# A change to a kernel

A Trainium2 kernel in raw Bass. Each change is traced through the code before it is run; then its result is given, and at the end why.

## The inputs

From the reference program:

~~~python
kernel_name = 'mk_vit_tower_d1_tok_img256_r4_a9f777'
~~~

The reference program's inputs, by name, type and shape:

~~~text
x: float32 [16, 1, 128, 512]
L0_tok_W: float32 [64, 64]
L0_tok_b: float32 [64]
L0_tok_pos_embed: float32 [1, 1024, 64]
L0_attn_kln_weight: float32 [8, 1, 8]
L0_attn_kln_bias: float32 [8, 1, 8]
L0_attn_vln_weight: float32 [8, 1, 8]
L0_attn_vln_bias: float32 [8, 1, 8]
L0_ffn_gate_w: float32 [64, 16]
L0_ffn_gate_b: float32 [16]
L0_ffn_w1: float32 [16, 64, 128]
L0_ffn_b1: float32 [16, 128]
L0_ffn_w2: float32 [16, 128, 64]
L0_ffn_b2: float32 [16, 64]
L0_ffn_gamma: float32 [64]
L0_ffn_beta: float32 [64]
~~~

## The kernel

This version passes the check below. Parts that the changes do not touch are left out, as marked.

~~~python
from contextlib import ExitStack
import concourse.bass as bass
from concourse import mybir
F32 = mybir.dt.float32
U32 = mybir.dt.uint32
ALU = mybir.AluOpType
ACT = mybir.ActivationFunctionType
AX_X = mybir.AxisListType.X
P = 128
B = 16
N = 1024
T = N // P
C = 64
HEADS = 8
HD = C // HEADS
GROUPS = T * HEADS
NE = 16
FH = 128
UN = P // NE
CHUNKS = FH // UN
W = 512
TILES = N // W
TT = W // P
STEP = CHUNKS * TILES
BANKS = 7
GRING = STEP
RRING = 4
EPS = 1e-5
TURN = 8
POOL_SLOTS = (1, 3, 5)
def on_pool(g):
    return g % TURN in POOL_SLOTS
def pool_gated(g):
    return g // TURN * len(POOL_SLOTS) + sum(x <= g % TURN for x in POOL_SLOTS)
def dve_gated(g):
    return g + 1 - pool_gated(g)
def has(batch):
    return 0 <= batch < B
def tower(nc, patches, tok_w, pos, vectors, kv_weight, kv_bias, per_row, w1, w2, b2, fixed, out):
    with ExitStack() as ctx:
        def sb(name, shape, dt=F32):
            return ctx.enter_context(nc.sbuf_tensor(name, shape, dt))
        def sem(name):
            return ctx.enter_context(nc.semaphore(name))
        fixed_sb = sb("fixed_sb", [P, 2 * P + NE + T])
# ... lines 46 to 71 left out
        b2f = sb("b2f", [P, C])
# ... lines 73 to 121 left out
        wt2 = sb("wt2", [P, T])
        hit1 = sb("hit1", [P, T * NE])
        hit2 = sb("hit2", [P, T * NE])
        gat1 = sb("gat1", [P, T * NE])
        gat2 = sb("gat2", [P, T * NE])
        gates = sb("gates", [P, T * NE])
        spread = sb("spread", [P, N])
        gt = [sb(f"gt{i}", [P, N]) for i in range(2)]
        rl = [sb(f"rl{i}", [P, W]) for i in range(RRING)]
        hg = [sb(f"hg{i}", [P, W]) for i in range(GRING)]
        yt = sb("yt", [P, W])
        yc = sb("yc", [P, T * C])
        sq3 = sb("sq3", [P, T * C])
# ... lines 135 to 140 left out
        ps = [ctx.enter_context(nc.psum_tensor(f"ps{i}", [P, W], F32)) for i in range(BANKS)]
        py = ctx.enter_context(nc.psum_tensor("py", [P, W], F32))
        pos_in, embed_in, ffn_in = sem("pos_in"), sem("embed_in"), sem("ffn_in")
        wt_in, b1_in, w2_in, b2_in = sem("wt_in"), sem("b1_in"), sem("w2_in"), sem("b2_in")
# ... lines 145 to 158 left out
        ht_turned, ht_copied = sem("ht_turned"), sem("ht_copied")
# ... lines 160 to 168 left out
        logits_done, logit_ready, top_ready, topi_ready, topf_ready, gap_ready, egap_ready = (
            sem(x) for x in ("logits_done", "logit_ready", "top_ready", "topi_ready", "topf_ready",
                             "gap_ready", "egap_ready"))
        gden_ready, wt1_ready, wt2_ready, hits_ready, gats_ready, gates_ready = (
            sem(x) for x in ("gden_ready", "wt1_ready", "wt2_ready", "hits_ready", "gats_ready",
                             "gates_ready"))
        spread_ready = sem("spread_ready")
        g_turned, g_copied = sem("g_turned"), sem("g_copied")
        s_done, relu_done = sem("s_done"), sem("relu_done")
        gated_dve, gated_pool = sem("gated_dve"), sem("gated_pool")
        y_pairs, y_copied, f_done = (sem(x) for x in ("y_pairs", "y_copied", "f_done"))
        yc_ready, ss3_ready, std3_ready = (sem(x) for x in ("yc_ready", "ss3_ready", "std3_ready"))
        rstd3_ready, yn_ready, yg_ready, res_ready = (
            sem(x) for x in ("rstd3_ready", "yn_ready", "yg_ready", "res_ready"))
        def wait(eng, s, value):
            if value > 0:
                eng.wait_ge(s, value)
        def bank_of(g):
            return g % STEP % BANKS
        def tile_of(q):
            return slice(q % TILES * W, (q % TILES + 1) * W)
        def blocks(buf):
            return buf[:, :].rearrange("p (t c) -> p t c", t=T)
        def block_of(t):
            return slice(t * C, (t + 1) * C)
        def heads(buf):
            return buf[:, :].rearrange("p (g d) -> p g d", d=HD)
        def per_block(small, n=C):
            return small[:, :].unsqueeze(2).to_broadcast([P, T, n])
        def per_head(small):
            return small[:, :].unsqueeze(2).to_broadcast([P, GROUPS, HD])
        def over_blocks(row, n=C):
            return row[:, :].unsqueeze(1).to_broadcast([P, T, n])
        def pipeline(step):
            for s in range(B + 1):
                step(s, s % 2)
        block = ctx.enter_context(nc.Block())
        @block.sync
        def _(sp):
            def load(k, par):
                wait(sp, loaded, 16 * k)
                wait(sp, embedded, k - 1)
                sp.dma_start(xin[par][:, :], patches[k, :, :]).then_inc(loaded, 16)
            def store(k):
                wait(sp, stored, 16 * k)
                sp.wait_ge(res_ready, k + 1)
                sp.dma_start(out[k, :, :], res[:, :]).then_inc(stored, 16)
            load(0, 0)
            sp.dma_start(posb[:, :], pos[:, :]).then_inc(pos_in, 16)
            load(1, 1)
            sp.dma_start(kwv[:, :], kv_weight[:, :]).then_inc(embed_in, 16)
            sp.dma_start(kvaug[C:C + 1, :], kv_bias.unsqueeze(0)).then_inc(embed_in, 16)
            sp.dma_start(b1s[:, :], per_row[:, NE:NE + CHUNKS]).then_inc(b1_in, 16)
            sp.wait_ge(zero_ready, 2)
            for row in range(2):
                half = slice(row * C, (row + 1) * C)
                sp.dma_start(gw2[half, row * NE:(row + 1) * NE], per_row[half, 0:NE]).then_inc(ffn_in, 16)
            sp.dma_start(w2f[:, :], w2[:, :]).then_inc(w2_in, 16)
            load(2, 0)
            sp.dma_start(w1f[:, :], w1[:, :]).then_inc(ffn_in, 16)
            load(3, 1)
            def step(s, par):
                if has(s + 4):
                    load(s + 4, par)
                if has(s - 1):
                    store(s - 1)
            pipeline(step)
            sp.wait_ge(stored, 16 * B)
        @block.gpsimd
        def _(pool):
            nc.gpsimd.memset(b2f[:, :], 0.0).then_inc(zero_ready, 1)
            nc.gpsimd.memset(gw2[:, :], 0.0).then_inc(zero_ready, 1)
            nc.gpsimd.memset(naug[:, :, C:C + 1], 1.0).then_inc(ones_ready, 1)
            nc.gpsimd.memset(epsc[:, :], EPS).then_inc(ones_ready, 1)
            nc.gpsimd.memset(one8[:, :], 1.0).then_inc(one8_ready, 1)
            pool.wait_ge(zero_ready, 2)
            pool.dma_start(b2f[0:P:UN, :], b2[:, :]).then_inc(b2_in, 16)
            def center_tokens(k):
                pool.wait_ge(mean1_ready, k + 1)
                wait(pool, ht_turned, k)
                wait(pool, sqt_ready, k)
                nc.gpsimd.tensor_tensor(blocks(hcen), blocks(h[k % 3]), per_block(nmean1),
                                        ALU.add).then_inc(hcen_ready, 1)
            def add_attention(k):
                pool.wait_ge(osc_ready, k + 1)
                wait(pool, hb_ready, k)
                wait(pool, xn_ready, k)
                nc.gpsimd.tensor_tensor(h2[:, :], osc[:, :], h[k % 3][:, :], ALU.add).then_inc(h2_ready, 1)
            def exp_gap(k):
                pool.wait_ge(gap_ready, k + 1)
                wait(pool, wt2_ready, k)
                nc.gpsimd.tensor_tensor(egap[:, :], euler[:, :], gap[:, :], ALU.pow).then_inc(egap_ready, 1)
            def gate_sum(k):
                pool.wait_ge(egap_ready, k + 1)
                wait(pool, wt1_ready, k)
                nc.gpsimd.tensor_tensor(gden[:, :], egap[:, :], one8[:, :], ALU.add).then_inc(gden_ready, 1)
            def experts(buf):
                return buf[:, :].rearrange("p (t e) -> p t e", e=NE)
            def weigh_experts(k):
                pool.wait_ge(wt1_ready, k + 1)
                pool.wait_ge(hits_ready, k + 1)
                wait(pool, spread_ready, k)
                nc.gpsimd.tensor_tensor(wt2[:, :], egap[:, :], wt1[:, :], ALU.mult).then_inc(wt2_ready, 1)
                nc.gpsimd.tensor_tensor(experts(gat1), experts(hit1), per_block(wt1, NE),
                                        ALU.mult).then_inc(gats_ready, 1)
                pool.wait_ge(wt2_ready, k + 1)
                nc.gpsimd.tensor_tensor(experts(gat2), experts(hit2), per_block(wt2, NE),
                                        ALU.mult).then_inc(gats_ready, 1)
                pool.wait_ge(gats_ready, 2 * k + 2)
                nc.gpsimd.tensor_tensor(gates[:, :], gat1[:, :], gat2[:, :], ALU.add).then_inc(gates_ready, 1)
            def shift_again(k):
                pool.wait_ge(rstd2_ready, k + 1)
                pool.wait_ge(nmean2_ready, k + 1)
                wait(pool, xn_ready, k)
                nc.gpsimd.tensor_tensor(shift2[:, :], nmean2[:, :], rstd2[:, :],
                                        ALU.mult).then_inc(shift2_ready, 1)
            def add_beta(k):
                pool.wait_ge(h2_ready, k + 1)
                wait(pool, res_ready, k - 3)
                nc.gpsimd.tensor_tensor(blocks(hb[k % 4]), blocks(h2), over_blocks(bet),
                                        ALU.add).then_inc(hb_ready, 1)
            def times_gamma(k):
                pool.wait_ge(yn_ready, k + 1)
                wait(pool, res_ready, k)
                nc.gpsimd.tensor_tensor(blocks(yg), blocks(yn), over_blocks(gam),
                                        ALU.mult).then_inc(yg_ready, 1)
            def add_residual(k):
                pool.wait_ge(yg_ready, k + 1)
                wait(pool, stored, 16 * k)
                nc.gpsimd.tensor_tensor(res[:, :], yg[:, :], hb[k % 4][:, :], ALU.add).then_inc(res_ready, 1)
            def gate_chunk(s, par, q):
                g = STEP * s + q
                n = pool_gated(g)
                pool.wait_ge(relu_done, n)
                wait(pool, y_pairs, (g - GRING) // 2 + 1)
                pool.wait_ge(g_copied, 2 * s + 2)
                nc.gpsimd.tensor_tensor(hg[g % GRING][:, :], rl[n % RRING][:, :], gt[par][:, tile_of(q)],
                                        ALU.mult).then_inc(gated_pool, 1)
            def bias_products():
                pool.wait_ge(w2_in, 16)
                pool.wait_ge(b1_in, 16)
                nc.gpsimd.tensor_tensor(wb[:, :].rearrange("p (n c) -> p n c", c=C),
                                        w2f[:, :].rearrange("p (n c) -> p n c", c=C),
                                        b1s[:, :].unsqueeze(2).to_broadcast([P, CHUNKS, C]),
                                        ALU.mult).then_inc(products_ready, 1)
            center_tokens(0)
# ... lines 315 to 326 left out
            def step(s, par):
                if has(s):
                    for q in range(STEP):
                        if on_pool(q):
                            gate_chunk(s, par, q)
                if has(s + 2):
                    add_attention(s + 2)
                if has(s + 3):
                    center_tokens(s + 3)
                if has(s + 1):
                    exp_gap(s + 1)
                    gate_sum(s + 1)
                if has(s + 2):
                    shift_again(s + 2)
                if has(s + 1):
                    weigh_experts(s + 1)
                if has(s - 1):
                    times_gamma(s - 1)
                    add_residual(s - 1)
                if has(s + 2):
                    add_beta(s + 2)
            pipeline(step)
        @block.scalar
        def _(act):
            act.dma_start(wt[:, :], tok_w[:, :]).then_inc(wt_in, 16)
            act.dma_start(vectors_sb[:, :], vectors.unsqueeze(0).to_broadcast([P, 3 * C + NE])).then_inc(pos_in, 16)
            act.dma_start(fixed_sb[:, :], fixed[:, :]).then_inc(embed_in, 16)
            act.wait_ge(ones_ready, 2)
            nc.scalar.activation(warm[:, :], epsc[:, :], ACT.Sqrt)
            def square_heads(k):
                act.wait_ge(hc_ready, k + 1)
                wait(act, hss_ready, k)
                nc.scalar.activation(sq1[:, :], hc[k % 2][:, :], ACT.Square).then_inc(sq1_ready, 1)
            def square_tokens(k):
                act.wait_ge(hcen_ready, k + 1)
                wait(act, ss1_ready, k)
                nc.scalar.activation(sqt[:, :], hcen[:, :], ACT.Square).then_inc(sqt_ready, 1)
            def roots(k):
                act.wait_ge(ss1_ready, k + 1)
                wait(act, rstd1_ready, k)
                wait(act, den_ready, k)
                nc.scalar.activation(std1[:, :], ss1[:, :], ACT.Sqrt, bias=epsc[:, 0:1],
                                     scale=1.0 / C).then_inc(std1_ready, 1)
                act.wait_ge(hss_ready, k + 1)
                nc.scalar.activation(hstd[:, :], hss[:, :], ACT.Sqrt,
                                     scale=1.0 / (HD - 1)).then_inc(hstd_ready, 1)
            def copy_ht(k):
                act.wait_ge(ht_turned, k + 1)
                wait(act, attended, k)
                nc.scalar.activation(ht[:, :], ps[1][:, :], ACT.Copy).then_inc(ht_copied, 1)
            def copy_m(k):
                act.wait_ge(m_done, k + 1)
                nc.scalar.activation(maug[:, :], ps[5][0:C + 1, 0:C + 1], ACT.Copy).then_inc(m_copied, 1)
            def copy_t(k):
                act.wait_ge(t_done, k + 1)
                nc.scalar.activation(tm[:, :], ps[5][0:C + 1, 0:C], ACT.Copy).then_inc(t_copied, 1)
            def root_again(k):
                act.wait_ge(stats_ready, k + 1)
                wait(act, rstd2_ready, k)
                wait(act, shift2_ready, k)
                nc.scalar.activation(std2[:, :], stats2[:, :, 1], ACT.Sqrt,
                                     bias=epsc[:, 0:1]).then_inc(std2_ready, 1)
                nc.scalar.activation(nmean2[:, :], stats2[:, :, 0], ACT.Copy,
                                     scale=-1.0).then_inc(nmean2_ready, 1)
            def normalise_again(k):
                act.wait_ge(shift2_ready, k + 1)
                wait(act, yc_ready, k - 2)
                wait(act, x_turned, k - 2)
                for t in range(T):
                    last = nc.scalar.activation(xn[k % 3][:, block_of(t)], h2[:, block_of(t)], ACT.Identity,
                                                bias=shift2[:, t:t + 1], scale=rstd2[:, t:t + 1])
                last.then_inc(xn_ready, 1)
            def copy_x(k, par, bank=4):
                act.wait_ge(x_turned, k + 1)
                wait(act, s_done, STEP * (k - 1))
                nc.scalar.activation(xs[par][:, :], ps[bank][:, :], ACT.Copy).then_inc(xs_ready, 1)
            def spread_gates(k):
                act.wait_ge(gates_ready, k + 1)
                wait(act, g_turned, 2 * k)
                nc.scalar.activation(spread[:, :].rearrange("p (g u) -> p g u", u=UN),
                                     gates[:, :].unsqueeze(2).to_broadcast([P, T * NE, UN]),
                                     ACT.Copy).then_inc(spread_ready, 1)
            def copy_gates(k, par, half):
                act.wait_ge(g_turned, 2 * k + half + 1)
                wait(act, y_pairs, CHUNKS * (k - 1))
                nc.scalar.activation(gt[par][:, half * W:(half + 1) * W], ps[2 + half][:, :],
                                     ACT.Copy).then_inc(g_copied, 1)
            def copy_y(k):
                act.wait_ge(y_pairs, CHUNKS * (k + 1))
                wait(act, f_done, k)
                nc.scalar.activation(yt[:, :], py[:, :], ACT.Copy).then_inc(y_copied, 1)
            def square_last(k):
                act.wait_ge(yc_ready, k + 1)
                for t in range(T):
                    last = nc.scalar.activation(sq3[:, block_of(t)], yc[:, block_of(t)], ACT.Square,
                                                accum_out=ss3[:, t:t + 1])
                last.then_inc(ss3_ready, 1)
            def root_last(k):
                act.wait_ge(ss3_ready, k + 1)
                wait(act, rstd3_ready, k)
                nc.scalar.activation(std3[:, :], ss3[:, :], ACT.Sqrt, bias=epsc[:, 0:1],
                                     scale=1.0 / C).then_inc(std3_ready, 1)
            def scale_last(k):
                act.wait_ge(rstd3_ready, k + 1)
                wait(act, yg_ready, k)
                for t in range(T):
                    last = nc.scalar.activation(yn[:, block_of(t)], yc[:, block_of(t)], ACT.Copy,
                                                scale=rstd3[:, t:t + 1])
                last.then_inc(yn_ready, 1)
            def relu(s, q):
                g = STEP * s + q
                n = pool_gated(g)
                c = q // TILES
                act.wait_ge(s_done, g + 1)
                wait(act, gated_pool, n - RRING)
                nc.scalar.activation(rl[n % RRING][:, :], ps[bank_of(g)][:, :], ACT.Relu,
                                     bias=b1s[:, c:c + 1]).then_inc(relu_done, 1)
            def negate_b1():
                act.wait_ge(b1_in, 16)
                nc.scalar.activation(nb1[:, :], b1s[:, :], ACT.Copy, scale=-1.0).then_inc(nb1_ready, 1)
            def centre_out_weights():
                act.wait_ge(nmeans_ready, 1)
# ... lines 449 to 480 left out
            def step(s, par):
                if has(s):
                    for q in range(STEP):
                        if on_pool(q):
                            relu(s, q)
                if s == 0:
                    copy_x(1, 1, bank=1)
                if has(s + 3):
                    square_heads(s + 3)
                    square_tokens(s + 3)
                if has(s - 1):
                    square_last(s - 1)
                    root_last(s - 1)
                if has(s + 2):
                    root_again(s + 2)
                if has(s + 3):
                    roots(s + 3)
                if has(s + 2):
                    normalise_again(s + 2)
                if has(s + 1):
                    spread_gates(s + 1)
                if has(s - 1):
                    scale_last(s - 1)
                if has(s):
                    copy_y(s)
                if has(s + 3):
                    copy_m(s + 3)
                if has(s + 1):
                    copy_gates(s + 1, 1 - par, 0)
                    copy_gates(s + 1, 1 - par, 1)
                if has(s + 3):
                    copy_ht(s + 3)
                    copy_t(s + 3)
                if has(s + 2):
                    copy_x(s + 2, par)
            pipeline(step)
        @block.vector
        def _(dve):
            dve.wait_ge(pos_in, 2 * 16)
            nc.vector.tensor_tensor(blocks(posb), blocks(posb), over_blocks(tokb),
                                    ALU.add).then_inc(pos_ready, 1)
            dve.wait_ge(pos_ready, 1)
            def kv_diagonals():
# ... lines 524 to 529 left out
            def add_position(k, bank=6):
                dve.wait_ge(embedded, k + 1)
                wait(dve, h2_ready, k - 2)
                nc.vector.tensor_tensor(h[k % 3][:, :], ps[bank][:, :], posb[:, :], ALU.add).then_inc(h_ready, 1)
            def head_sums(k):
                dve.wait_ge(h_ready, k + 1)
                nc.vector.tensor_reduce(hsum[:, :], heads(h[k % 3]), AX_X, ALU.add).then_inc(sums_ready, 1)
            def token_sums(k):
                dve.wait_ge(sums_ready, k + 1)
                nc.vector.tensor_reduce(sum1[:, :], hsum[:, :].rearrange("p (t g) -> p t g", g=HEADS),
                                        AX_X, ALU.add).then_inc(sum1_ready, 1)
                nc.vector.tensor_scalar(hmean[:, :], hsum[:, :], 1.0 / HD, None,
                                        ALU.mult).then_inc(hmean_ready, 1)
            def token_mean(k):
                dve.wait_ge(sum1_ready, k + 1)
                wait(dve, hcen_ready, k)
                nc.vector.tensor_scalar(nmean1[:, :], sum1[:, :], -1.0 / C, None,
                                        ALU.mult).then_inc(mean1_ready, 1)
            def center_heads(k):
                dve.wait_ge(hmean_ready, k + 1)
                nc.vector.tensor_tensor(heads(hc[k % 2]), heads(h[k % 3]), per_head(hmean),
                                        ALU.subtract).then_inc(hc_ready, 1)
            def head_squares(k):
                dve.wait_ge(sq1_ready, k + 1)
                wait(dve, hstd_ready, k)
                nc.vector.tensor_reduce(hss[:, :], heads(sq1), AX_X, ALU.add).then_inc(hss_ready, 1)
            def token_squares(k):
                dve.wait_ge(sqt_ready, k + 1)
                wait(dve, std1_ready, k)
                nc.vector.tensor_reduce(ss1[:, :], blocks(sqt), AX_X, ALU.add).then_inc(ss1_ready, 1)
            def groups(buf):
                return buf[:, :].rearrange("p (t g) -> p t g", g=HEADS)
            def token_scale(k, par):
                dve.wait_ge(std1_ready, k + 1)
                nc.vector.reciprocal(rstd1[par][:, :], std1[:, :]).then_inc(rstd1_ready, 1)
            def head_denominators(k):
                dve.wait_ge(std1_ready, k + 1)
                dve.wait_ge(hstd_ready, k + 1)
                nc.vector.scalar_tensor_tensor(groups(den), per_block(std1, HEADS), EPS, groups(hstd),
                                               ALU.mult, ALU.add).then_inc(den_ready, 1)
            def invert_heads(k):
                dve.wait_ge(den_ready, k + 1)
                nc.vector.reciprocal(rden[:, :], den[:, :]).then_inc(rden_ready, 1)
            def normalise_heads(k):
                dve.wait_ge(rden_ready, k + 1)
                wait(dve, m_done, k)
                nc.vector.tensor_tensor(
                    naug[:, :, 0:C].rearrange("p t (g d) -> p t g d", d=HD),
                    hc[k % 2][:, :].rearrange("p (t g d) -> p t g d", g=HEADS, d=HD),
                    rden[:, :].rearrange("p (t g) -> p t g", g=HEADS).unsqueeze(3)
                    .to_broadcast([P, T, HEADS, HD]), ALU.mult).then_inc(n_ready, 1)
            def attention_matrix(k):
                dve.wait_ge(kv_done, k + 1)
# ... lines 583 to 586 left out
            def add_identity(k):
                dve.wait_ge(am0_ready, k + 1)
                wait(dve, attended, k)
                nc.vector.tensor_tensor(am[:, :], am0[:, :], eye[:, :], ALU.add).then_inc(am_ready, 1)
            def scale_attention(k, par):
                dve.wait_ge(attended, k + 1)
                wait(dve, h2_ready, k)
                nc.vector.tensor_tensor(blocks(osc), blocks(ps[6]), per_block(rstd1[par]),
                                        ALU.mult).then_inc(osc_ready, 1)
            def statistics(k, half):
                if half == 0:
                    dve.wait_ge(h2_ready, k + 1)
                for t in range(half * TT, half * TT + TT):
                    last = nc.vector.bn_stats(halves[:, t, :], h2[:, t * C:(t + 1) * C])
                last.then_inc(halves_ready, 1)
# ... lines 602 to 608 left out
            def scale_again(k):
                dve.wait_ge(std2_ready, k + 1)
                wait(dve, xn_ready, k)
                nc.vector.reciprocal(rstd2[:, :], std2[:, :]).then_inc(rstd2_ready, 1)
            def experts(buf):
                return buf[:, :].rearrange("p (t e) -> p t e", e=NE)
            def add_gate_bias(k):
                dve.wait_ge(logits_done, k + 1)
                nc.vector.tensor_tensor(experts(logit), ps[4][:, 0:T * NE].rearrange("p (t e) -> p t e", e=NE),
                                        over_blocks(gbias, NE), ALU.add).then_inc(logit_ready, 1)
            def top_values(k):
                dve.wait_ge(logit_ready, k + 1)
                for t in range(T):
                    last = nc.vector.max(top[:, t, :], logit[:, t * NE:(t + 1) * NE])
                last.then_inc(top_ready, 1)
            def top_gap(k):
                dve.wait_ge(top_ready, k + 1)
                wait(dve, egap_ready, k)
                nc.vector.tensor_tensor(gap[:, :], top[:, :, 1], top[:, :, 0],
                                        ALU.subtract).then_inc(gap_ready, 1)
            def top_places(k):
                dve.wait_ge(top_ready, k + 1)
                for t in range(T):
                    last = nc.vector.max_index(topi[:, t, :], top[:, t, :], logit[:, t * NE:(t + 1) * NE])
                last.then_inc(topi_ready, 1)
            def places_as_floats(k):
                dve.wait_ge(topi_ready, k + 1)
                nc.vector.tensor_copy(topf[:, :, :], topi[:, :, 0:2]).then_inc(topf_ready, 1)
            def mark_experts(k):
                dve.wait_ge(topf_ready, k + 1)
                wait(dve, gates_ready, k)
                for hit, n in ((hit1, 0), (hit2, 1)):
                    last = nc.vector.tensor_tensor(
                        hit[:, :].rearrange("p (t e) -> p t e", e=NE), over_blocks(expert_no, NE),
                        topf[:, :, n:n + 1].to_broadcast([P, T, NE]), ALU.is_equal)
                last.then_inc(hits_ready, 1)
            def first_weight(k):
                dve.wait_ge(gden_ready, k + 1)
                wait(dve, gats_ready, 2 * k)
                nc.vector.reciprocal(wt1[:, :], gden[:, :]).then_inc(wt1_ready, 1)
            def gate_chunk(s, par, q):
                g = STEP * s + q
                c = q // TILES
                dve.wait_ge(s_done, g + 1)
                wait(dve, y_pairs, (g - GRING) // 2 + 1)
                dve.wait_ge(g_copied, 2 * s + q % TILES + 1)
                if s == 0 and q == 0:
                    dve.wait_ge(nb1_ready, 1)
                nc.vector.scalar_tensor_tensor(hg[g % GRING][:, :], ps[bank_of(g)][:, :], nb1[:, c:c + 1],
                                               gt[par][:, tile_of(q)], ALU.max,
                                               ALU.mult).then_inc(gated_dve, 1)
            def by_chunk(buf):
                return buf[:, :].rearrange("p (n c) -> p n c", c=C)
            def out_weight_means():
                dve.wait_ge(w2_in, 16)
                nc.vector.tensor_reduce(w2m[:, :], by_chunk(w2f), AX_X, ALU.add).then_inc(means_ready, 1)
                dve.wait_ge(means_ready, 1)
                nc.vector.tensor_scalar(nw2m[:, :], w2m[:, :], -1.0 / C, None, ALU.mult).then_inc(nmeans_ready, 1)
            def out_bias():
                dve.wait_ge(products_ready, 1)
                dve.wait_ge(b2_in, 16)
                nc.vector.tensor_reduce(wbs[:, :], wb[:, :].rearrange("p (n c) -> p c n", c=C), AX_X,
                                        ALU.add).then_inc(bias_summed, 1)
                nc.vector.tensor_reduce(wbt[:, :], wb[:, :].rearrange("p (r m c) -> p c r m", m=TURN // TILES, c=C)
                                        [:, :, :, TURN // TILES - 1], AX_X, ALU.add).then_inc(bias_summed, 1)
                dve.wait_ge(bias_summed, 2)
                nc.vector.tensor_tensor(b2c[:, 0:C], wbs[:, :], b2f[:, :], ALU.add).then_inc(bias_added, 1)
                nc.vector.tensor_tensor(b2c[:, C:2 * C], wbt[:, :], b2f[:, :], ALU.add).then_inc(bias_added, 1)
                dve.wait_ge(bias_added, 2)
                nc.vector.tensor_reduce(b2m[:, :], b2c[:, :].rearrange("p (n c) -> p n c", c=C), AX_X,
                                        ALU.add).then_inc(bias_means, 1)
                dve.wait_ge(bias_means, 1)
                for n, row in enumerate((b2x, b2y)):
                    nc.vector.scalar_tensor_tensor(row[:, :], b2m[:, n:n + 1].to_broadcast([P, C]), -1.0 / C,
                                                   b2c[:, n * C:(n + 1) * C], ALU.mult,
                                                   ALU.add).then_inc(out_weights, 1)
            def add_ffn(k):
                dve.wait_ge(f_done, k + 1)
                dve.wait_ge(xn_ready, k + 1)
                wait(dve, yn_ready, k)
                nc.vector.tensor_tensor(yc[:, :], ps[1][:, :], xn[k % 3][:, :], ALU.add).then_inc(yc_ready, 1)
            def invert_last(k):
                dve.wait_ge(std3_ready, k + 1)
                nc.vector.reciprocal(rstd3[:, :], std3[:, :]).then_inc(rstd3_ready, 1)
# ... lines 693 to 748 left out
            def step(s, par):
                if has(s + 3):
                    add_position(s + 3)
                if has(s + 2):
                    attention_matrix(s + 2)
                    add_identity(s + 2)
                if has(s):
                    for q in range(STEP):
                        if not on_pool(q):
                            gate_chunk(s, par, q)
                if has(s + 1):
                    add_gate_bias(s + 1)
                if has(s + 2):
                    scale_attention(s + 2, par)
                if has(s + 3):
                    head_sums(s + 3)
                    token_sums(s + 3)
                    token_mean(s + 3)
                if has(s + 1):
                    top_values(s + 1)
                    top_gap(s + 1)
                if has(s + 3):
                    center_heads(s + 3)
                if has(s - 1):
                    add_ffn(s - 1)
                if has(s + 2):
                    statistics(s + 2, 0)
                    statistics(s + 2, 1)
                    aggregate(s + 2)
                if has(s + 3):
                    head_squares(s + 3)
                    token_squares(s + 3)
                if has(s + 2):
                    scale_again(s + 2)
                if has(s + 1):
                    top_places(s + 1)
                    places_as_floats(s + 1)
                    mark_experts(s + 1)
                    first_weight(s + 1)
                if s == 0:
                    out_bias()
                if has(s - 1):
                    invert_last(s - 1)
                if has(s + 3):
                    token_scale(s + 3, 1 - par)
                    head_denominators(s + 3)
                    invert_heads(s + 3)
                    normalise_heads(s + 3)
            pipeline(step)
        @block.tensor
        def _(pe):
# ... lines 800 to 805 left out
            def bank_after_slot(s, n):
                if has(s):
                    slot_read(STEP * s + n)
            def embed_patches(k, par, bank=6):
                pe.wait_ge(loaded, 16 * (k + 1))
                if bank == 6:
                    wait(pe, osc_ready, k - 1)
                    wait(pe, h_ready, k)
                for j in range(TT):
                    last = nc.tensor.matmul(ps[bank][:, j * P:(j + 1) * P], xin[par][:, j * P:(j + 1) * P],
                                            wt[:, :], start=True, stop=True)
                last.then_inc(embedded, 1)
            def turn_tokens(k):
                if k == 0:
                    pe.wait_ge(embed_in, 3 * 16)
                pe.wait_ge(hcen_ready, k + 1)
                wait(pe, yc_ready, k - 3)
                wait(pe, ht_copied, k)
                for j in range(TT):
                    last = nc.tensor.transpose(ps[1][:, j * P:(j + 1) * P], hcen[:, j * P:(j + 1) * P], eye[:, :])
                last.then_inc(ht_turned, 1)
            def gram(k):
                if k == 0:
                    pe.wait_ge(ones_ready, 2)
                pe.wait_ge(n_ready, k + 1)
                wait(pe, am0_ready, k)
                for t in range(T):
                    last = nc.tensor.matmul(ps[5][0:C + 1, 0:C + 1], naug[:, t, :], naug[:, t, :],
                                            start=(t == 0), stop=(t == T - 1))
                last.then_inc(m_done, 1)
            def times_v(k):
                if k == 0:
                    pe.wait_ge(kv_weights, 2)
                pe.wait_ge(m_copied, k + 1)
                nc.tensor.matmul(ps[5][0:C + 1, 0:C], maug[:, :], vaug[:, :], start=True,
                                 stop=True).then_inc(t_done, 1)
            def times_k(k):
                pe.wait_ge(t_copied, k + 1)
                nc.tensor.matmul(ps[5][:, 0:C], kaug[:, :], tm[:, :], start=True,
                                 stop=True).then_inc(kv_done, 1)
# ... lines 846 to 855 left out
            def turn_x(k, bank=4):
                pe.wait_ge(xn_ready, k + 1)
                if k == 0:
                    pe.wait_ge(h_ready, 2)
                elif bank == 4:
                    pe.wait_ge(logit_ready, k)
                else:
                    bank_after_slot(k - 1, 29)
                for j in range(TT):
                    last = nc.tensor.transpose(ps[bank][:, j * P:(j + 1) * P], xn[k % 3][:, j * P:(j + 1) * P], eye[:, :])
                last.then_inc(x_turned, 1)
# ... lines 867 to 874 left out
                last.then_inc(logits_done, 1)
            def turn_gates(k, half):
                pe.wait_ge(spread_ready, k + 1)
                if k == 0:
                    pe.wait_ge(h_ready, 3)
                for j in range(TT):
                    b = 2 * j + half
                    last = nc.tensor.transpose(ps[2 + half][:, j * P:(j + 1) * P],
                                               spread[:, b * P:(b + 1) * P], eye[:, :])
                last.then_inc(g_turned, 1)
            def small_read(s, n):
                if n == 1:
                    pe.wait_ge(ht_copied, min(s + 3, B))
                if n in (2, 3):
                    pe.wait_ge(g_copied, 2 * s + n - 1)
                if n == 4 and s == 0:
                    pe.wait_ge(logit_ready, 1)
                elif n == 4:
                    pe.wait_ge(xs_ready, min(s + 2, B))
                if n == 5:
                    pe.wait_ge(am0_ready, min(s + 3, B))
                if n == 6:
                    pe.wait_ge(h_ready, min(s + 4, B))
# ... lines 898 to 911 left out
            def combine(s, par, c):
                g = STEP * s + TILES * c
                pe.wait_ge(gated_dve, dve_gated(g + 1))
                pe.wait_ge(gated_pool, pool_gated(g + 1))
                if c == 0:
                    wait(pe, y_copied, s)
                    if s == 0:
                        pe.wait_ge(centred, 1)
                for tile in range(TILES):
                    last = nc.tensor.matmul(py[tile * C:(tile + 1) * C, :], w2s[:, c * C:(c + 1) * C],
                                            hg[(g + tile) % GRING][:, :], start=c == 0, stop=c == CHUNKS - 1,
                                            skip_group_check=True)
                if c == CHUNKS - 2:
                    if s == 0:
                        pe.wait_ge(out_weights, 2)
                    for tile in range(TILES):
                        last = nc.tensor.matmul(py[tile * C:(tile + 1) * C, :], (b2x, b2y)[tile][:, :],
                                                gt[par][:, tile * W:(tile + 1) * W], start=False, stop=False,
                                                skip_group_check=True)
                last.then_inc(y_pairs, 1)
            def tokens_again(k):
                pe.wait_ge(y_copied, k + 1)
# ... lines 934 to 960 left out
            def step(s, par):
                if has(s):
                    for q in range(STEP):
                        hidden(s, par, q)
                if s == 0:
                    turn_x(1, bank=1)
                    attention(2)
                    gate_logits(1, 1)
                else:
                    if has(s + 1):
                        gate_logits(s + 1, 1 - par)
                    if has(s + 2):
                        attention(s + 2)
                if has(s - 1):
                    tokens_again(s - 1)
                if has(s):
                    for c in range(CHUNKS):
                        combine(s, par, c)
                if has(s + 3):
                    gram(s + 3)
                if has(s + 1):
                    turn_gates(s + 1, 0)
                    turn_gates(s + 1, 1)
                if has(s + 3):
                    turn_tokens(s + 3)
                    times_v(s + 3)
                if has(s + 2):
                    turn_x(s + 2)
                if has(s + 4):
                    embed_patches(s + 4, par)
                if has(s + 3):
                    times_k(s + 3)
            pipeline(step)
def kernel(x, L0_tok_W, L0_tok_b, L0_tok_pos_embed, L0_attn_kln_weight, L0_attn_kln_bias,
           L0_attn_vln_weight, L0_attn_vln_bias, L0_ffn_gate_w, L0_ffn_gate_b, L0_ffn_w1, L0_ffn_b1,
           L0_ffn_w2, L0_ffn_b2, L0_ffn_gamma, L0_ffn_beta):
    import numpy as np
    import concourse.bacc as bacc
    from concourse.bass_utils import run_bass_kernel_spmd
    patches = np.asarray(x).reshape(B, 16, 8, 64, 8).transpose(0, 2, 4, 1, 3).reshape(B, C, P, TT, 2)
    w1 = np.asarray(L0_ffn_w1).reshape(NE, C, CHUNKS, UN).transpose(1, 2, 0, 3).reshape(C, CHUNKS * P)
    w2 = np.asarray(L0_ffn_w2).reshape(NE, CHUNKS, UN, C).transpose(0, 2, 1, 3).reshape(P, CHUNKS * C)
    b1 = np.asarray(L0_ffn_b1).reshape(NE, CHUNKS, UN).transpose(0, 2, 1).reshape(P, CHUNKS)
    k_w, v_w, k_b, v_b = (np.asarray(v).reshape(C) for v in (
        L0_attn_kln_weight, L0_attn_vln_weight, L0_attn_kln_bias, L0_attn_vln_bias))
    gate_w = np.asarray(L0_ffn_gate_w)
    tok_w = np.zeros((P, P), np.float32)
    tok_w[:C, :C] = tok_w[C:, C:] = np.asarray(L0_tok_W).T
    head = np.arange(P) // HD
    fixed = np.zeros((P, 2 * P + NE + T), np.float32)
    fixed[:, :P] = np.eye(P)
    fixed[:, P:2 * P] = (head[:, None] == head[None, :]).astype(np.float32) / np.float32(N)
# ... lines 1013 to 1027 left out
    nc = bacc.Bacc("TRN2", target_bir_lowering=False, num_devices=1)
    given, args = {}, []
    for name, a in arrays.items():
        a = np.ascontiguousarray(a)
        given[f"in_{name}"] = a
        args.append(nc.dram_tensor(f"in_{name}", a.shape, mybir.dt.from_np(a.dtype),
                                   kind="ExternalInput").ap())
    out = nc.dram_tensor("out", (B, P, T * C), F32, kind="ExternalOutput").ap()
    tower(nc, *args, out)
    r = run_bass_kernel_spmd(nc, [given], core_ids=[0])
    return r.results[0]["out"].reshape(B, N, C)
~~~

## The check

Each version is built for the chip and then run in the instruction-level simulator with its race detector on. The run must end, and the outputs must be finite and agree with the reference within bounds. A version can fail by a data race, a semaphore race, a deadlock, NaN or inf, wrong values, a read of memory that it has not written, or a refusal by the build. The simulator fills memory that was never written with NaN and refuses most reads of bytes that still belong to an earlier tile. The race detector takes semaphore waits and drains, with what follows from them, as order. Queue order serves between TensorE's matmuls and transposes, except in the row-tile case below; on another engine it does not order a compute instruction's write after an earlier compute instruction's read, whatever the distance. It also counts as data races, when nothing orders them, two engines on one PSUM bank and 32-partition quadrant, reads included; two matmuls from different row tiles of one tiling mode into one bank and quadrant; and two Pool instructions in which different Q7 cores both read or both write the same 16 partitions, the cores being counted from each operand's start partition. A wait on an engine's compute instruction covers its earlier compute instructions. Most reads of SBUF or PSUM bytes last written under another tensor's name are refused, padding included.

## Change 1, to the kernel above

~~~diff
--- before.py
+++ after.py
@@ -36,7 +36,7 @@
     return g + 1 - pool_gated(g)
 def has(batch):
     return 0 <= batch < B
-def tower(nc, patches, tok_w, pos, vectors, kv_weight, kv_bias, per_row, w1, w2, b2, fixed, out):
+def tower(nc, patches, tok_w, pos, vectors, kv_weight, kv_bias, per_row, w1, w2, b2, fixed, gates_turned, out):
     with ExitStack() as ctx:
         def sb(name, shape, dt=F32):
             return ctx.enter_context(nc.sbuf_tensor(name, shape, dt))
@@ -125,6 +125,7 @@
         gat1 = sb("gat1", [P, T * NE])
         gat2 = sb("gat2", [P, T * NE])
         gates = sb("gates", [P, T * NE])
+        gates32 = sb("gates32", [P, T * NE])
         spread = sb("spread", [P, N])
         gt = [sb(f"gt{i}", [P, N]) for i in range(2)]
         rl = [sb(f"rl{i}", [P, W]) for i in range(RRING)]
@@ -174,6 +175,7 @@
                              "gates_ready"))
         spread_ready = sem("spread_ready")
         g_turned, g_copied = sem("g_turned"), sem("g_copied")
+        gates32_ready, gates_out, gates_in = (sem(x) for x in ("gates32_ready", "gates_out", "gates_in"))
         s_done, relu_done = sem("s_done"), sem("relu_done")
         gated_dve, gated_pool = sem("gated_dve"), sem("gated_pool")
         y_pairs, y_copied, f_done = (sem(x) for x in ("y_pairs", "y_copied", "f_done"))
@@ -213,6 +215,18 @@
                 wait(sp, stored, 16 * k)
                 sp.wait_ge(res_ready, k + 1)
                 sp.dma_start(out[k, :, :], res[:, :]).then_inc(stored, 16)
+            def turn_gates_in_memory(k, par):
+                sp.wait_ge(gates32_ready, k)
+                wait(sp, gates_in, UN * 16 * (k - 1))
+                for a in range(P // 32):
+                    sp.dma_start(gates_turned[:, 32 * a:32 * (a + 1)].rearrange("(b i) j -> i b j", i=32),
+                                 gates32[32 * a:32 * (a + 1), :].rearrange("i (b j) -> i b j", j=32)
+                                 ).then_inc(gates_out, 16)
+                sp.wait_ge(gates_out, P // 32 * 16 * k)
+                wait(sp, y_pairs, CHUNKS * (k - 1))
+                for u in range(UN):
+                    sp.dma_start(gt[par][u * NE:(u + 1) * NE, :],
+                                 gates_turned.rearrange("(e t) j -> e (t j)", t=T)).then_inc(gates_in, 16)
             load(0, 0)
             sp.dma_start(posb[:, :], pos[:, :]).then_inc(pos_in, 16)
             load(1, 1)
@@ -230,6 +244,8 @@
             def step(s, par):
                 if has(s + 4):
                     load(s + 4, par)
+                if has(s + 1):
+                    turn_gates_in_memory(s + 1, 1 - par)
                 if has(s - 1):
                     store(s - 1)
             pipeline(step)
@@ -242,7 +258,7 @@
             nc.gpsimd.memset(epsc[:, :], EPS).then_inc(ones_ready, 1)
             nc.gpsimd.memset(one8[:, :], 1.0).then_inc(one8_ready, 1)
             pool.wait_ge(zero_ready, 2)
-            pool.dma_start(b2f[0:P:UN, :], b2[:, :]).then_inc(b2_in, 16)
+            pool.dma_start(b2f[0:NE, :], b2[:, :]).then_inc(b2_in, 16)
             def center_tokens(k):
                 pool.wait_ge(mean1_ready, k + 1)
                 wait(pool, ht_turned, k)
@@ -267,7 +283,9 @@
             def weigh_experts(k):
                 pool.wait_ge(wt1_ready, k + 1)
                 pool.wait_ge(hits_ready, k + 1)
-                wait(pool, spread_ready, k)
+                if k == 1:
+                    pool.wait_ge(spread_ready, 1)
+                wait(pool, gates32_ready, k - 1)
                 nc.gpsimd.tensor_tensor(wt2[:, :], egap[:, :], wt1[:, :], ALU.mult).then_inc(wt2_ready, 1)
                 nc.gpsimd.tensor_tensor(experts(gat1), experts(hit1), per_block(wt1, NE),
                                         ALU.mult).then_inc(gats_ready, 1)
@@ -275,7 +293,8 @@
                 nc.gpsimd.tensor_tensor(experts(gat2), experts(hit2), per_block(wt2, NE),
                                         ALU.mult).then_inc(gats_ready, 1)
                 pool.wait_ge(gats_ready, 2 * k + 2)
-                nc.gpsimd.tensor_tensor(gates[:, :], gat1[:, :], gat2[:, :], ALU.add).then_inc(gates_ready, 1)
+                nc.gpsimd.tensor_tensor(gates[:, :].rearrange("p (e t) -> p t e", t=T), experts(gat1), experts(gat2),
+                                        ALU.add).then_inc(gates_ready, 1)
             def shift_again(k):
                 pool.wait_ge(rstd2_ready, k + 1)
                 pool.wait_ge(nmean2_ready, k + 1)
@@ -301,7 +320,10 @@
                 n = pool_gated(g)
                 pool.wait_ge(relu_done, n)
                 wait(pool, y_pairs, (g - GRING) // 2 + 1)
-                pool.wait_ge(g_copied, 2 * s + 2)
+                if s == 0:
+                    pool.wait_ge(g_copied, 2)
+                else:
+                    pool.wait_ge(gates_in, UN * 16 * s)
                 nc.gpsimd.tensor_tensor(hg[g % GRING][:, :], rl[n % RRING][:, :], gt[par][:, tile_of(q)],
                                         ALU.mult).then_inc(gated_pool, 1)
             def bias_products():
@@ -331,15 +353,14 @@
                             gate_chunk(s, par, q)
                 if has(s + 2):
                     add_attention(s + 2)
-                if has(s + 3):
-                    center_tokens(s + 3)
                 if has(s + 1):
                     exp_gap(s + 1)
                     gate_sum(s + 1)
+                    weigh_experts(s + 1)
+                if has(s + 3):
+                    center_tokens(s + 3)
                 if has(s + 2):
                     shift_again(s + 2)
-                if has(s + 1):
-                    weigh_experts(s + 1)
                 if has(s - 1):
                     times_gamma(s - 1)
                     add_residual(s - 1)
@@ -403,9 +424,9 @@
             def spread_gates(k):
                 act.wait_ge(gates_ready, k + 1)
                 wait(act, g_turned, 2 * k)
-                nc.scalar.activation(spread[:, :].rearrange("p (g u) -> p g u", u=UN),
-                                     gates[:, :].unsqueeze(2).to_broadcast([P, T * NE, UN]),
-                                     ACT.Copy).then_inc(spread_ready, 1)
+                nc.scalar.activation(spread[:, :].rearrange("p (t u e) -> p t u e", u=UN, e=NE),
+                                     gates[:, :].rearrange("p (e t) -> p t e", t=T).unsqueeze(2)
+                                     .to_broadcast([P, T, UN, NE]), ACT.Copy).then_inc(spread_ready, 1)
             def copy_gates(k, par, half):
                 act.wait_ge(g_turned, 2 * k + half + 1)
                 wait(act, y_pairs, CHUNKS * (k - 1))
@@ -485,29 +506,24 @@
                             relu(s, q)
                 if s == 0:
                     copy_x(1, 1, bank=1)
-                if has(s + 3):
-                    square_heads(s + 3)
-                    square_tokens(s + 3)
                 if has(s - 1):
                     square_last(s - 1)
                     root_last(s - 1)
+                if has(s + 3):
+                    square_heads(s + 3)
+                    square_tokens(s + 3)
                 if has(s + 2):
                     root_again(s + 2)
                 if has(s + 3):
                     roots(s + 3)
                 if has(s + 2):
                     normalise_again(s + 2)
-                if has(s + 1):
-                    spread_gates(s + 1)
                 if has(s - 1):
                     scale_last(s - 1)
                 if has(s):
                     copy_y(s)
                 if has(s + 3):
                     copy_m(s + 3)
-                if has(s + 1):
-                    copy_gates(s + 1, 1 - par, 0)
-                    copy_gates(s + 1, 1 - par, 1)
                 if has(s + 3):
                     copy_ht(s + 3)
                     copy_t(s + 3)
@@ -646,12 +662,19 @@
                 dve.wait_ge(gden_ready, k + 1)
                 wait(dve, gats_ready, 2 * k)
                 nc.vector.reciprocal(wt1[:, :], gden[:, :]).then_inc(wt1_ready, 1)
+            def turn_gates_32(k):
+                dve.wait_ge(gates_ready, k + 1)
+                wait(dve, gates_out, P // 32 * 16 * (k - 1))
+                nc.vector.transpose(gates32[:, :], gates[:, :]).then_inc(gates32_ready, 1)
             def gate_chunk(s, par, q):
                 g = STEP * s + q
                 c = q // TILES
                 dve.wait_ge(s_done, g + 1)
                 wait(dve, y_pairs, (g - GRING) // 2 + 1)
-                dve.wait_ge(g_copied, 2 * s + q % TILES + 1)
+                if s == 0:
+                    dve.wait_ge(g_copied, q % TILES + 1)
+                else:
+                    dve.wait_ge(gates_in, UN * 16 * s)
                 if s == 0 and q == 0:
                     dve.wait_ge(nb1_ready, 1)
                 nc.vector.scalar_tensor_tensor(hg[g % GRING][:, :], ps[bank_of(g)][:, :], nb1[:, c:c + 1],
@@ -760,17 +783,24 @@
                     add_gate_bias(s + 1)
                 if has(s + 2):
                     scale_attention(s + 2, par)
+                if has(s + 1):
+                    top_values(s + 1)
+                    top_gap(s + 1)
+                    top_places(s + 1)
+                    places_as_floats(s + 1)
+                if has(s - 1):
+                    add_ffn(s - 1)
+                if has(s + 1):
+                    mark_experts(s + 1)
+                    first_weight(s + 1)
                 if has(s + 3):
                     head_sums(s + 3)
                     token_sums(s + 3)
                     token_mean(s + 3)
                 if has(s + 1):
-                    top_values(s + 1)
-                    top_gap(s + 1)
+                    turn_gates_32(s + 1)
                 if has(s + 3):
                     center_heads(s + 3)
-                if has(s - 1):
-                    add_ffn(s - 1)
                 if has(s + 2):
                     statistics(s + 2, 0)
                     statistics(s + 2, 1)
@@ -780,11 +810,6 @@
                     token_squares(s + 3)
                 if has(s + 2):
                     scale_again(s + 2)
-                if has(s + 1):
-                    top_places(s + 1)
-                    places_as_floats(s + 1)
-                    mark_experts(s + 1)
-                    first_weight(s + 1)
                 if s == 0:
                     out_bias()
                 if has(s - 1):
@@ -885,8 +910,8 @@
             def small_read(s, n):
                 if n == 1:
                     pe.wait_ge(ht_copied, min(s + 3, B))
-                if n in (2, 3):
-                    pe.wait_ge(g_copied, 2 * s + n - 1)
+                if n in (2, 3) and s == 0:
+                    pe.wait_ge(g_copied, n - 1)
                 if n == 4 and s == 0:
                     pe.wait_ge(logit_ready, 1)
                 elif n == 4:
@@ -976,18 +1001,15 @@
                 if has(s):
                     for c in range(CHUNKS):
                         combine(s, par, c)
+                if has(s + 4):
+                    embed_patches(s + 4, par)
                 if has(s + 3):
                     gram(s + 3)
-                if has(s + 1):
-                    turn_gates(s + 1, 0)
-                    turn_gates(s + 1, 1)
-                if has(s + 3):
                     turn_tokens(s + 3)
-                    times_v(s + 3)
                 if has(s + 2):
                     turn_x(s + 2)
-                if has(s + 4):
-                    embed_patches(s + 4, par)
+                if has(s + 3):
+                    times_v(s + 3)
                 if has(s + 3):
                     times_k(s + 3)
             pipeline(step)
@@ -998,9 +1020,9 @@
     import concourse.bacc as bacc
     from concourse.bass_utils import run_bass_kernel_spmd
     patches = np.asarray(x).reshape(B, 16, 8, 64, 8).transpose(0, 2, 4, 1, 3).reshape(B, C, P, TT, 2)
-    w1 = np.asarray(L0_ffn_w1).reshape(NE, C, CHUNKS, UN).transpose(1, 2, 0, 3).reshape(C, CHUNKS * P)
-    w2 = np.asarray(L0_ffn_w2).reshape(NE, CHUNKS, UN, C).transpose(0, 2, 1, 3).reshape(P, CHUNKS * C)
-    b1 = np.asarray(L0_ffn_b1).reshape(NE, CHUNKS, UN).transpose(0, 2, 1).reshape(P, CHUNKS)
+    w1 = np.asarray(L0_ffn_w1).reshape(NE, C, CHUNKS, UN).transpose(1, 2, 3, 0).reshape(C, CHUNKS * P)
+    w2 = np.asarray(L0_ffn_w2).reshape(NE, CHUNKS, UN, C).transpose(2, 0, 1, 3).reshape(P, CHUNKS * C)
+    b1 = np.asarray(L0_ffn_b1).reshape(NE, CHUNKS, UN).transpose(2, 0, 1).reshape(P, CHUNKS)
     k_w, v_w, k_b, v_b = (np.asarray(v).reshape(C) for v in (
         L0_attn_kln_weight, L0_attn_vln_weight, L0_attn_kln_bias, L0_attn_vln_bias))
     gate_w = np.asarray(L0_ffn_gate_w)
@@ -1032,7 +1054,8 @@
         given[f"in_{name}"] = a
         args.append(nc.dram_tensor(f"in_{name}", a.shape, mybir.dt.from_np(a.dtype),
                                    kind="ExternalInput").ap())
+    gates_turned = nc.dram_tensor("gates_turned", (T * NE, P), F32, kind="Internal").ap()
     out = nc.dram_tensor("out", (B, P, T * C), F32, kind="ExternalOutput").ap()
-    tower(nc, *args, out)
+    tower(nc, *args, gates_turned, out)
     r = run_bass_kernel_spmd(nc, [given], core_ids=[0])
     return r.results[0]["out"].reshape(B, N, C)
~~~

### Trace

1. The diff, in order.
- `tower` gains the DRAM operand `gates_turned`; SBUF gains `gates32` [128,128]; the semaphores `gates32_ready`, `gates_out`, `gates_in` are new.
- SP gains `turn_gates_in_memory`: `gates32` → `gates_turned` → `gt[par]`.
- `b2f` is filled at rows 0:16 instead of 0:P:8.
- Pool: `weigh_experts` changes its wait and runs earlier, `gates` is stored as (e t), and `gate_chunk` waits on `gates_in` for s≥1.
- ACT: `spread_gates` writes (t u e), both gate helpers leave the steps, and `square_last`/`root_last` move up.
- DVE: `turn_gates_32` is new, `gate_chunk` changes its wait, and the top-2 work and `add_ffn` move up.
- PE: `small_read` for banks 2 and 3 waits only at s=0, `turn_gates` leaves the steps, and embed, turn and times are reordered.
- Host: `w1`, `w2`, `b1` rows become u*16+e, and an Internal DRAM tensor [128,128] is added.

2. Constants: UN=8, CHUNKS=16, TILES=2, W=512, TT=4, STEP=32. `gates32` adds 512 bytes per partition, which is small.

3. Expert rows. `w1` goes to (C, CHUNKS, UN, NE), so column u*16+e. `w2` and `b1` go to (UN, NE, ...), the same row. `b2f[0:NE, :]` is the u=0 row of each expert and the rest is zeroed; `pool.wait_ge(zero_ready, 2)` orders the memset before the DMA. These agree with each other.

4. Semaphores of the new path. At k=1, `turn_gates_32(1)` brings `gates32_ready` to 1; SP waits 1, issues 4 DMAs and waits `gates_out` 64, then issues 8 DMAs, bringing `gates_in` to 128. Step 1 waits `UN * 16 * s` = 128. At k=8, SP waits `gates_in` 896, `gates_out` 512 and `y_pairs` 112. At k=15 it waits 1792, 960 and 224, and step 15 reads after 1920. Each wait is the full total of all DMAs issued so far, so no partial count can meet it. The Trainium skill's page on DMA says only the full increment means that the data landed, and these waits have that form.

5. Can `gt[par]` be overwritten too early? Batch k reuses the buffer of k-2, and `wait(sp, y_pairs, CHUNKS * (k - 1))` covers all combines of batch k-2, each of which waited `gated_dve` and `gated_pool`. `gates_turned` is rewritten only after `gates_in` 128*(k-1). `gates32` is rewritten only after `gates_out` 64*(k-1). `gates` of k=1 is written after `spread_ready` 1, and of k=2 after `gates32_ready` 1. No unordered pair here.

6. Do `gat1`, `hit1` and `topf` lose an order? `gates32_ready` k-1 follows `gates_ready` k, so the old `gat1` and `gat2` reads are done. `mark_experts` still waits `gates_ready` k. `places_as_floats(k)` rewrites `topf` after DVE waited in `turn_gates_32(k-1)` for `gates_ready` k, which Pool gives only after `hits_ready` k. For k=1, the `g_copied` wait of the step 0 chunks carries the same chain. Ordered.

7. PSUM after the PE reorder. `embed_patches(s+4)` writes bank 6 after `osc_ready` s+3 and `h_ready` s+4; `turn_tokens(s+3)` writes bank 1 after `yc_ready` s; `turn_x(s+2)` writes bank 4 after `logit_ready` s+2. Banks 2 and 3 now hold only hidden slots for s≥1; slots 30 and 31 of step s are read before `combine` c=15 passes its gated waits, ahead of the next hidden on the PE queue. `slot_read` and `hidden` are left out, but this order does not need them.

8. Is there a cycle in step s? DVE: scaling releases Pool's `add_attention`; `top_gap` releases `exp_gap` and `gate_sum`; `first_weight` releases `weigh_experts`; that releases `turn_gates_32`. `center_tokens` waits `mean1_ready`, issued by DVE before `turn_gates_32`. ACT's `square_last(s-1)` waits on `add_ffn(s-1)`, now earlier on DVE, which needs `f_done` from PE ahead of the combines. ACT's `copy_m`, `copy_ht`, `copy_t`, `copy_x` meet PE's gram, turn_tokens, turn_x, times_v: `copy_t` needs `times_v`, which needs `copy_m` and a `turn_x` whose `xn` ACT has already made. SP needs embed of the step before, then `res_ready` s. No cycle in the printed lines.

9. Operands. The DVE transpose is SBUF to SBUF with both sizes multiples of 32. DMA partitions come from dim 0 on each SBUF side. The Pool add touches SBUF only. The spread copy has three free dims with matching shapes [P,T,UN,NE]. `gates32` and `gates_turned` are written in full before their first read.

10. Where does each gate value land? The Trainium skill's VectorE page says the transpose gives independently transposed 32×32 blocks, so `gates32[32a+i, 32b+j] = gates[32a+j, 32b+i]`. The four DMAs put this at `gates_turned[32b+i, 32a+j]`, so `gates_turned[m, p] = gates[p, m]`, with m = 8e+t. The full turn is right.

11. The load view `"(e t) j -> e (t j)"` gives `gt[u*16+e, 128t+p]`. Tile 0, columns 0..511, then holds t = 0,1,2,3; tile 1 holds t = 4,5,6,7. Is that the order the consumers use? The old writer has `b = 2 * j + half` and puts block b at columns half*512 + 128j. So tile 0 held t = 0,2,4,6 and tile 1 held t = 1,3,5,7.

12. Could t be permuted elsewhere to match? `gates[:, :].rearrange("p (e t) -> p t e", t=T)` takes `experts(gat1)` with the same t, as stored by `top[:, t, :]`. The new `spread_gates` keeps t as the 128-column block and still feeds `b = 2 * j + half` for batch 0. So batch 0 is split by parity and batches 1 to 15 by halves, out of the same `gates` layout.

13. Which order does the FFN side have? `turn_x` transposes `xn[:, 128j:128j+128]`, that is blocks 2j (rows 0..63) and 2j+1 (rows 64..127) into the same columns of `xs`. One 64-row half of `xs` is therefore one parity. `hidden` is left out, but the diff leaves it alone and it served parity-ordered gates in all batches of the passing version. `combine` likewise puts tile r at `py[r*C:...]`, and `add_ffn` adds the result to `xn` in natural order.

14. Concrete case, batch 1: tile 0, columns 128..255, has hidden units of t=2, while `gt` there carries the gates of t=1. Only column blocks t=0 (tile 0, j=0) and t=7 (tile 1, j=3) agree. Six of eight token blocks are multiplied by another token's gates, in `hg` on both DVE and Pool and in the bias product with `gt`. Top-2 expert choices differ between tokens, so the FFN term is wrong for 15 batches. All values remain finite.

15. Weighing. The orders, counts and operands close; the certain fault is the token order of `gt` for k≥1. It shows only in the comparison, and the one reservation is how large the FFN term is against the check's bounds, which the printed lines do not give. The forecast is wrong values.

Verdict before the run: it gives wrong values (chance of passing: 6 in 100).

### Result

The version failed with a data race.

~~~text
PsumBankConflict: PSUM bank conflict (core 0): PE WRITE(ps1) and the earlier DVE READ(ps1) both use PSUM bank 1, partitions 0-31, and nothing orders them: the earlier instruction is DVE instruction #1214 and engine PE is only synchronized with DVE instructions through #1194.
Prior Instruction I-6092 : DVE TensorTensor wait:S[yn_ready]>=13 out=[dt.float32@yc_set:[[512, 128], [1, 512]]] in=[dt.float32@ps1_set:[[512, 128], [1, 512]], dt.float32@xn1_set:[[512, 128], [1, 512]]] op=AluOpType.add  update:S[yc_ready]++1
Current Instruction I-9123 :  PE Matmult wait:S[ht_copied]>=16 out=[dt.float32@ps1_set:[[512, 128], [1, 512]]] in=[dt.float32@xs1_set+32768:[[512, 64], [1, 512]], dt.float32@w1f_set+131072:[[2048, 64], [1, 128]]] start_tensor_calc=True stop_tensor_calc=True tile_size=(64, 128) tile_position=(64, 0)  update:S[s_done]++1
~~~

## Trying a fix

The PE matmul that waits `ht_copied` 16 is step 15's slot 1 in bank 1; the DVE read, waiting `yn_ready` 13, is `add_ffn(13)` from step 14, #1214. In step 14 `turn_tokens(17)` and `turn_x(16)` do not exist, and `ht_copied` 16 came from step 12. The removed `turn_gates(15)` had supplied the order: its `spread_ready` wait followed `first_weight(15)`, then behind `add_ffn(13)`. `small_read` must wait `yc_ready` s-1. Counting back 19 DVE instructions makes `add_gate_bias(15)` #1195, past #1194: bank 4 has the same slip, and the slot 1 wait covers it. Steps 11 to 14 name a second, hidden fault: halves instead of parities in `gt`. Storing positions h*4+m in `gates`, and turning block `half * TT + j`, serves both paths without another DMA dimension.

~~~diff
--- before.py
+++ after.py
@@ -294,5 +294,7 @@
                                         ALU.mult).then_inc(gats_ready, 1)
                 pool.wait_ge(gats_ready, 2 * k + 2)
-                nc.gpsimd.tensor_tensor(gates[:, :].rearrange("p (e t) -> p t e", t=T), experts(gat1), experts(gat2),
+                nc.gpsimd.tensor_tensor(gates[:, :].rearrange("p (e h m) -> p m h e", h=TILES, m=TT),
+                                        gat1[:, :].rearrange("p (m h e) -> p m h e", h=TILES, m=TT),
+                                        gat2[:, :].rearrange("p (m h e) -> p m h e", h=TILES, m=TT),
                                         ALU.add).then_inc(gates_ready, 1)
             def shift_again(k):
@@ -904,5 +906,5 @@
                     pe.wait_ge(h_ready, 3)
                 for j in range(TT):
-                    b = 2 * j + half
+                    b = half * TT + j
                     last = nc.tensor.transpose(ps[2 + half][:, j * P:(j + 1) * P],
                                                spread[:, b * P:(b + 1) * P], eye[:, :])
@@ -911,4 +913,5 @@
                 if n == 1:
                     pe.wait_ge(ht_copied, min(s + 3, B))
+                    wait(pe, yc_ready, s - 1)
                 if n in (2, 3) and s == 0:
                     pe.wait_ge(g_copied, n - 1)
~~~

The new wait puts `add_ffn(s-2)`, and the DVE work ahead of it, before slot 1 of step s. It closes no cycle, because that add needs only `f_done` of the PE's previous step. Gate position h*4+m now meets token block 2m+h in both paths, so the values should agree. The remaining risks are the four-dimensional Pool add, which the build must accept, and an ordering loss in the last steps that the early stop hid. Chance of passing: 85 in 100.

The patched version passed the check.

The run confirms that the patch cures the race and makes the values agree; it was not run on a chip. The `yc_ready` wait makes the PE stand behind `add_ffn(13)` in step 15, which bank 1 needs; in the earlier steps the waits of `turn_tokens` and `turn_x` already gave that order. `hidden`, which calls `small_read`, is left out, so that the slot 1 wait comes ahead of the slot 4 write rests on the message, which shows the `ht_copied` wait on slot 1, and on the PE queue. The bank 4 order and the two gate hunks were not tested alone. "needs only `f_done`" is false: `add_ffn` also waits `xn_ready` k+1 and `yn_ready` k, both met from earlier work.

## Why change 1 failed

The deciding rule stands under "The check" and on the Trainium skill's PSUM page: two engines on one bank and quadrant need an order, reads included. Before the change the `spread_ready` wait of `turn_gates` supplied it for the last steps. A chip can be harmed too: the page names `PSUM_COLLISION` and wrong reads, and the matmul may overwrite the sum before it is read. A collision on a chip is not run.

The second fault has its own rule: column block j of tile h in `gt` must carry the gates of the token block 2j+h, the order that `turn_x` gives the hidden units.

The trace in hindsight. Step 7 went wrong. It closed bank 1 with "`turn_tokens(s+3)` writes bank 1 after `yc_ready` s", assuming that this protects every step, and for the removed `turn_gates` looked only at banks 2 and 3. Under `if has(s + 3)` that wait ends at step 12. Tracing `small_read` with n == 1 at s = 15, and the waits that left with `turn_gates`, would have shown `add_ffn(13)` unordered. Its clause "`turn_x(s+2)` writes bank 4 after `logit_ready` s+2" has the same gap: that wait ends at step 13, and the slot 4 matmul of step 15 has no order after `add_gate_bias(15)`. In step 8, "SP needs embed of the step before" is off by one: `load(s + 4)` waits `embedded` s+3, whose last embed stands in PE step s-2, so no cycle arises from it. Step 15's "The orders, counts and operands close" fails for the same reason.

Steps 10 to 14 found a second fault that the arithmetic supports. The race stopped the run before any comparison, so its effect on values was not seen by itself. The patched version does not have it: place h*4+m of each expert holds token block 2m+h, and `b = half * TT + j` gives batch 0 the same order.

To carry over. When a change removes or moves instructions that wait, on any engine, list what those waits ordered transitively for every shared buffer and PSUM bank, then test the last steps, where `has(s + 2)` and `has(s + 3)` drop the other waits. A wrong-value fault does not excuse leaving that undone, since the race is met first.
